# A change to a kernel

A Trainium2 kernel in raw Bass for eight cores. Each change is traced through the code before it is run; then its result is given, and at the end why.

## The inputs

From the reference program:

~~~python
kernel_name = 'mk_recurrent_d1_jaxref_1024_3e0338'
def setup_inputs(seed: int = 0):
    np.random.seed(seed)
    _w = jnp.asarray
    def _L0_attn_setup():
        import jax, jax.numpy as jnp
        import numpy as np
        B, S, D = (8, 2048, 1024)
        key = jax.random.key(seed)
        k1, k2, k3, k4 = jax.random.split(key, 4)
        return {'hidden_states': jax.random.normal(k1, (B, S, D), dtype=jnp.float32), 'w_dec_attn': jax.random.normal(k2, (D, D), dtype=jnp.float32), 'w_out': jax.random.normal(k3, (D, 2 * D), dtype=jnp.float32) * 0.02, 'b_out': jnp.zeros((D,), dtype=jnp.float32)}
    _L0_attn_in = _L0_attn_setup()
    def _L0_ffn_setup():
        import jax, jax.numpy as jnp
        import numpy as np
        HIDDEN = 1024
        INTER = 4096
        N_EXPERTS = 8
        TOP_K = 2
        INIT_STD = 0.02
        key = jax.random.key(seed)
        ks = jax.random.split(key, 6)
        x = jax.random.normal(ks[0], (2, 1024, HIDDEN), dtype=jnp.float32)
        Wg = jax.random.normal(ks[1], (N_EXPERTS, HIDDEN), dtype=jnp.float32) * INIT_STD
        W1 = jax.random.normal(ks[2], (N_EXPERTS, HIDDEN, INTER), dtype=jnp.float32) * INIT_STD
        b1 = jnp.zeros((N_EXPERTS, INTER), dtype=jnp.float32)
        W2 = jax.random.normal(ks[3], (N_EXPERTS, INTER, HIDDEN), dtype=jnp.float32) * INIT_STD
        b2 = jnp.zeros((N_EXPERTS, HIDDEN), dtype=jnp.float32)
        return {'x': x, 'Wg': Wg, 'W1': W1, 'b1': b1, 'W2': W2, 'b2': b2}
    _L0_ffn_in = _L0_ffn_setup()
    _d = {
        "L0_attn_hidden_states": _L0_attn_in["hidden_states"],
        "L0_attn_w_dec_attn": _L0_attn_in["w_dec_attn"],
        "L0_attn_w_out": _L0_attn_in["w_out"],
        "L0_attn_b_out": _L0_attn_in["b_out"],
        "L0_ffn_Wg": _L0_ffn_in["Wg"],
        "L0_ffn_W1": _L0_ffn_in["W1"],
        "L0_ffn_b1": _L0_ffn_in["b1"],
        "L0_ffn_W2": _L0_ffn_in["W2"],
        "L0_ffn_b2": _L0_ffn_in["b2"],
    }
    _x0 = _d["L0_attn_hidden_states"]
    _d["L0_attn_hidden_states"] = jax.random.normal(jax.random.fold_in(jax.random.key(seed), 1), (2, 8192, 1024), dtype=_x0.dtype)
    del _x0
    return _d
~~~

## The kernel

This version passes the check below. Parts that the changes do not touch are left out, as marked.

~~~python
from contextlib import ExitStack
import numpy as np
import ml_dtypes
import concourse.bass as bass
import concourse.mybir as mybir
from concourse.bass_utils import run_bass_kernel_spmd
F32 = mybir.dt.float32
BF16 = mybir.dt.bfloat16
I32 = mybir.dt.int32
U8 = mybir.dt.uint8
AF = mybir.ActivationFunctionType
ALU = mybir.AluOpType
AX = mybir.AxisListType
D = 1024
NE = 8
S = 8192
TQ = 2048
NQT = 16
NEG = -3.0e38
KB = 1024
NB = 24
WID = [128 if b % 3 == 1 else 256 for b in range(NB)]
TILE0 = [sum(WID[:b]) // 128 for b in range(NB + 1)]
NTILE = TILE0[NB]
NSLOT = NTILE * 128
NPC = 32
NWROW = NE * 16 * 128
UNITS = [(c2, qt) for c2 in range(8) for qt in range(2 * c2, NQT)]
NU = len(UNITS)
PAIR_U0 = [min(u for u in range(NU) if UNITS[u][0] == c) for c in range(8)] + [NU]
def n_chunks(u):
    c2, qt = UNITS[u]
    return 1 if qt == 2 * c2 else 2
def is_last(u):
    c2, qt = UNITS[u]
    return qt // 2 == c2
def _plan():
    order, unit = [(c, j) for c in range(2) for j in (1, 2, 3)], [-1] * 6
    of7 = [(c, j) for c in (14, 15) for j in (1, 2, 3)]
    for p in range(7):
        u0, n = PAIR_U0[p], 16 - 2 * p
        if p < 6:
            order += [(c, j) for c in (2 * p + 2, 2 * p + 3) for j in (1, 2, 3)]
            unit += [u0 + i * (n - 2) // 6 for i in range(6)]
        if p >= 4:
            order += of7[2 * (p - 4):2 * (p - 4) + 2]
            unit += [u0 + (n - 2 if p < 6 else 0) + i for i in range(2)]
    return order, unit
ORDER, BEGIN = _plan()
NFIRST = NQT + 6
NXT = NQT + len(ORDER)
READY = [NQT + 1 + max(i for i, (c, _) in enumerate(ORDER) if c // 2 == p) for p in range(8)]
def key_tiles(u):
    return [NQT + i for i, at in enumerate(BEGIN) if at == u]
def build_nc():
    nc = bass.Bass("TRN2", target_bir_lowering=False)
    def din(name, shape, dt=F32):
        return nc.dram_tensor(name, shape, dt, kind="ExternalInput").ap()
    def scratch(name, shape, dt=BF16):
        return nc.dram_tensor(name, shape, dt, kind="Internal").ap()
    d_xq, d_xk = din("xq", [TQ, D]), din("xk", [S - TQ, D])
    d_mask = din("masks", [2, 128, 512], BF16)
    d_wdec, d_wout = din("w_dec", [8, 128, D]), din("w_out", [16, 128, D])
    d_bout, d_wg = din("b_out", [1, D]), din("WgT", [128, 64])
    d_w1, d_w2 = din("W1r", [NWROW + 128, 2048]), din("W2r", [NWROW + 128, 2048])
# ... lines 66 to 69 left out
    d_y = nc.dram_tensor("y", [TQ, D], F32, kind="ExternalOutput").ap()
    d_xs, d_os = scratch("x_sorted", [NSLOT, D]), scratch("o_sorted", [NSLOT, D])
    d_xT, d_xn = scratch("xT_own", [128, NQT * D]), scratch("xn_own", [128, NQT * D])
    d_ctx = scratch("ctx_own", [TQ, D])
    with ExitStack() as stack:
        e = stack.enter_context
        def sem(name):
            return e(nc.semaphore(name))
        rA = e(nc.sbuf_tensor("rA", [128, 32 * KB], U8))
        rB = e(nc.sbuf_tensor("rB", [128, 32 * KB], U8))
        rC = e(nc.sbuf_tensor("rC", [128, 64 * KB], U8))
        rD = e(nc.sbuf_tensor("rD", [128, 64 * KB], U8))
        idb = e(nc.sbuf_tensor("idb", [128, 128], BF16))
        cb = e(nc.sbuf_tensor("cb", [128, 256], BF16))
        cf = e(nc.sbuf_tensor("cf", [128, 64], F32))
        masks = e(nc.sbuf_tensor("masks_sb", [128, 1024], BF16))
        wgT = e(nc.sbuf_tensor("wgT", [128, 64], BF16))
        stats = e(nc.sbuf_tensor("stats", [128, 64], F32))
        nm = e(nc.sbuf_tensor("nm", [128, 128], F32))
        alpha = e(nc.sbuf_tensor("alpha", [128, 128], F32))
        rsum = e(nc.sbuf_tensor("rsum", [128, 128], F32))
        lsum = e(nc.sbuf_tensor("lsum", [128, 32], F32))
        pbuf = e(nc.sbuf_tensor("pbuf", [128, 2 * 1024], BF16))
        ptb = e(nc.sbuf_tensor("ptb", [128, 1024], BF16))
        cnb = e(nc.sbuf_tensor("cnb", [128, 1024], BF16))
        slot1 = e(nc.sbuf_tensor("slot1", [128, 16], I32))
        slot2 = e(nc.sbuf_tensor("slot2", [128, 16], I32))
        widx = e(nc.sbuf_tensor("widx", [128, NB * 16], I32))
        zero = cnb
        gw = e(nc.sbuf_tensor("gw", [128, 32], F32))
        b1s = e(nc.sbuf_tensor("b1s", [128, 96], F32))
        gate_b = e(nc.sbuf_tensor("gate_b", [128, 128], BF16))
        def part(r, lo, size, dt):
            return r[:, lo:lo + size].bitcast(dt)
        xT = part(rA, 0, 32 * KB, BF16)
        q_fm = part(rB, 0, 32 * KB, BF16)
        ctx = part(rC, 0, 64 * KB, F32)
        wdec = part(rC, 16 * KB, 16 * KB, BF16)
        xn_tm = part(rC, 32 * KB, 32 * KB, BF16)
        h_sb = [part(rC, 0, 16 * KB, BF16), part(rB, 0, 16 * KB, BF16)]
        wout = [part(rB, (16 + i * 2) * KB, 2 * KB, BF16) for i in range(8)]
        wout += [part(rC, i * 2 * KB, 2 * KB, BF16) for i in range(8)]
        xg = [part(rA, 12 * KB, 4 * KB, BF16), part(rC, 44 * KB, 4 * KB, BF16)]
        ost = [part(rC, 20 * KB + i * 2 * KB, 2 * KB, BF16) for i in range(4)]
        c_at = [(rD, c % 4 * 16 * KB) for c in range(14)] + [(rC, 0), (rC, 16 * KB)]
        kfm = [part(r, lo, 8 * KB, BF16) for r, lo in c_at]
        ktm = [part(r, lo + 8 * KB, 8 * KB, BF16) for r, lo in c_at]
        xst = [part(rD, (32 + i * 4) * KB, 4 * KB, F32) for i in range(4)]
        xst += [part(rC, i * 4 * KB, 4 * KB, F32) for i in range(4)]
        xst += [part(rA, i * 4 * KB, 4 * KB, F32) for i in range(3)]
        ring = [part(rA, (16 + i * 4) * KB, 4 * KB, BF16) for i in range(4)]
        ring += [part(rC, (32 + i * 4) * KB, 4 * KB, BF16) for i in range(3)]
        ring += [part(rD, (32 + i * 4) * KB, 4 * KB, BF16) for i in range(8)]
        ring += [part(rD, i * 4 * KB, 4 * KB, BF16) for i in range(8)]
        ring += [part(rA, i * 4 * KB, 4 * KB, BF16) for i in range(3)]
        ring += [part(rC, 16 * KB, 4 * KB, BF16), part(rC, 28 * KB, 4 * KB, BF16)]
        ring += [part(rC, (48 + i * 4) * KB, 4 * KB, BF16) for i in range(4)]
# ... lines 127 to 130 left out
        f_ctx = [part(rD, (56 + i * 2) * KB, 2 * KB, BF16) for i in range(4)]
        f_cT = [part(rA, (16 + i * 2) * KB, 2 * KB, BF16) for i in range(2)]
        f_gT = part(rA, 20 * KB, 4 * KB, BF16)
        f_b2, f_bo = part(rA, 24 * KB, 2 * KB, BF16), part(rA, 26 * KB, 2 * KB, BF16)
        f_th = [part(rC, (32 + i * 2) * KB, 2 * KB, BF16) for i in range(2)]
        f_sg = [part(rC, (36 + i * 2) * KB, 2 * KB, BF16) for i in range(2)]
# ... lines 137 to 145 left out
        rst, tie, thr1, thr2 = cf_r[:, 0:128], cf_r[:, 128:256], cf_r[:, 256:272], cf_r[:, 272:280]
        pairs_of, place40, count24 = cf_r[:, 280:312], cf_r[:, 312:352], cf_r[:, 352:376]
        own24, first8 = cf_r[:, 376:400], cf_r[:, 400:408]
        def xs_at(i):
            return (i % 8, i // 8 + 1) if i < NFIRST else (8 + (i - NFIRST) % 3, (i - NFIRST) // 3 + 1)
        psS = e(nc.psum_tensor("psS", [128, 2048], F32))
        psX = e(nc.psum_tensor("psX", [128, 1024], F32))
        psT = e(nc.psum_tensor("psT", [128, 1024], BF16))
        psK = e(nc.psum_tensor("psK", [128, 1024], BF16))
        TK = [psT, psK]
        HB = [psT[:, :].bitcast(F32), psK[:, :].bitcast(F32)]
        psO = [psS[:, 0:1024], psS[:, 1024:2048], psX[:, :]]
        l_c, l_k, l_wg = sem("l_c"), sem("l_k"), sem("l_wg")
        l_wdec = [sem("l_wdec0"), sem("l_wdec1")]
        l_x = [sem(f"l_x{i}") for i in range(11)]
        l_own = [sem("l_own0"), sem("l_own1")]
        l_w = [sem(f"l_w{i}") for i in range(NPC)]
        l_xg, l_b1 = [sem("l_xg0"), sem("l_xg1")], sem("l_b1")
        l_wo, l_fc = sem("l_wo"), sem("l_fc")
        l_f = [sem(f"l_f{i}") for i in range(4)]
        l_fx, l_o = [sem(f"l_fx{i}") for i in range(4)], [sem(f"l_o{i}") for i in range(4)]
        o_fill, o_sc, o_xT, o_xn, o_ctx = (sem(n) for n in ("o_fill", "o_sc", "o_xT", "o_xn", "o_ctx"))
        o_os = [sem(f"o_os{i}") for i in range(4)]
        o_y = [sem(f"o_y{i}") for i in range(4)]
        t_xT, t_q, t_lg, t_rt, t_gT = (sem(n) for n in ("t_xT", "t_q", "t_lg", "t_rt", "t_gT"))
        t_s, t_p, t_pv = sem("t_s"), sem("t_p"), sem("t_pv")
        t_h, t_w, t_o = sem("t_h"), sem("t_w"), sem("t_o")
        t_cT, t_out, t_yb = sem("t_cT"), sem("t_out"), sem("t_yb")
        v_step, v_zero, v_var, v_xT = sem("v_step"), sem("v_zero"), sem("v_var"), sem("v_xT")
        v_mask, v_gd, v_cnt, v_gT, v_slot, v_widx = (
            sem(n) for n in ("v_mask", "v_gd", "v_cnt", "v_gT", "v_slot", "v_widx"))
        v_nm, v_cx, v_cn, v_b1 = sem("v_nm"), sem("v_cx"), sem("v_cn"), sem("v_b1")
        v_o, v_cT, v_y, v_out = sem("v_o"), sem("v_cT"), sem("v_y"), sem("v_out")
        a_step, a_xn, a_q, a_ge = sem("a_step"), sem("a_xn"), sem("a_q"), sem("a_ge")
        a_e, a_p, a_h, a_ta, a_si = sem("a_e"), sem("a_p"), sem("a_h"), sem("a_ta"), sem("a_si")
        block = e(nc.Block())
        @block.sync
        def _(sp):
            def load_x(i):
                sl, turn = xs_at(i)
                if turn > 1:
                    sp.wait_ge(a_xn, i - 7 if i < NFIRST else i - 2)
                src = d_xq[i * 128:(i + 1) * 128, :] if i < 16 else d_xk[(3 * ORDER[i - 16][0] + ORDER[i - 16][1] - 1) * 128:
                                                                         (3 * ORDER[i - 16][0] + ORDER[i - 16][1]) * 128, :]
                sp.dma_start(out=xst[sl], in_=src).then_inc(l_x[sl], 16)
            load_x(0)
            sp.dma_start(out=cf[:, :], in_=d_cf[:, 0:64]).then_inc(l_c, 16)
            sp.dma_start(out=idb[:, :], in_=d_idb).then_inc(l_c, 16)
            for i in range(1, 4):
                load_x(i)
# ... lines 196 to 202 left out
            for i in range(16, NFIRST):
                load_x(i)
            sp.wait_ge(v_xT, 2)
            for c in range(2):
                sp.dma_start(out=ktm[c][:, 0:1024], in_=xn_tm[:, c * 1024:(c + 1) * 1024]).then_inc(l_own[0], 16)
                sp.dma_start(out=kfm[c][:, 0:1024], in_=xT[:, c * 1024:(c + 1) * 1024]).then_inc(l_own[0], 16)
            sp.wait_ge(v_xT, 8)
            sp.dma_start(out=d_xT[:, 0:8192], in_=xT[:, 0:8192]).then_inc(o_xT, 16)
            sp.wait_ge(t_q, 16)
            sp.wait_ge(t_lg, 8)
            sp.wait_ge(o_xT, 16)
            sp.wait_ge(l_own[0], 64)
            for i in key_tiles(0) + key_tiles(1):
                load_x(i)
            sp.wait_ge(a_xn, 16)
            sp.dma_start(out=d_xn, in_=xn_tm).then_inc(o_xn, 16)
            sp.wait_ge(v_xT, 16)
            sp.dma_start(out=d_xT[:, 8192:16384], in_=xT[:, 8192:16384]).then_inc(o_xT, 16)
            def load_own(p):
                for c in (2 * p, 2 * p + 1):
                    sp.dma_start(out=ktm[c][:, 0:1024], in_=d_xn[:, c * 1024:(c + 1) * 1024]).then_inc(l_own[p % 2], 16)
                    sp.dma_start(out=kfm[c][:, 0:1024], in_=d_xT[:, c * 1024:(c + 1) * 1024]).then_inc(l_own[p % 2], 16)
            def load_xg(b):
                if b >= 2:
                    sp.wait_ge(t_h, 32 * (b - 1))
                sp.dma_start_transpose(out=xg[b % 2][:, 0:8 * WID[b]].rearrange("p (c n) -> p c n", c=8),
                                       in_=d_xs[TILE0[b] * 128:TILE0[b + 1] * 128, :]).then_inc(l_xg[b % 2], 16)
            for u in range(NU):
                if u + 2 < NU:
                    for i in key_tiles(u + 2):
                        load_x(i)
                if u == 4:
                    sp.wait_ge(a_xn, NFIRST)
                    sp.wait_ge(v_widx, 1)
                    sp.wait_ge(o_xn, 16)
                    sp.wait_ge(o_xT, 2 * 16)
                    load_own(1)
                for p in range(2, 7):
                    if u == PAIR_U0[p - 1] + 1:
                        sp.wait_ge(t_pv, PAIR_U0[p - 1])
                        load_own(p)
                if u == PAIR_U0[5] + 2:
                    sp.wait_ge(v_cn, 8)
                    sp.wait_ge(l_own[1], 3 * 64)
                    load_own(7)
                if u == 16:
                    sp.wait_ge(o_sc, 32 * 16)
                    sp.wait_ge(t_q, 32)
                    sp.wait_ge(t_lg, 16)
                    load_xg(0)
                    sp.dma_start(out=b1all, in_=d_b1).then_inc(l_b1, 16)
                if u == PAIR_U0[5] + 3:
                    sp.wait_ge(v_cn, 12)
                    load_xg(1)
                if is_last(u):
                    qt = UNITS[u][1]
                    sp.wait_ge(v_cn, qt + 1)
                    sp.dma_start(out=d_ctx[qt * 128:(qt + 1) * 128, :], in_=cnb[:, :]).then_inc(o_ctx, 16)
            def load_f(qt):
                sl = qt % 4
                sp.dma_start(out=f_xT[sl], in_=d_xT[:, qt * 1024:(qt + 1) * 1024]).then_inc(l_f[sl], 16)
                sp.dma_start(out=f_ctx[sl], in_=d_ctx[qt * 128:(qt + 1) * 128, :]).then_inc(l_f[sl], 16)
            def load_fx(qt):
                sp.dma_start(out=f_x[qt % 4], in_=d_xq[qt * 128:(qt + 1) * 128, :]).then_inc(l_fx[qt % 4], 16)
            for b in range(NB):
                if b + 2 < NB:
                    load_xg(b + 2)
                if b == NB - 1:
                    sp.wait_ge(t_h, NB * 32)
                    sp.wait_ge(o_ctx, NQT * 16)
                    for qt in range(4):
                        load_f(qt)
                    for qt in range(4):
                        load_fx(qt)
                for n in range(TILE0[b], TILE0[b + 1]):
                    sp.wait_ge(v_o, n + 1)
                    sp.dma_start(out=d_os[n * 128:(n + 1) * 128, :], in_=ost[n % 4]).then_inc(o_os[n % 4], 16)
            for qt in range(NQT):
                sl = qt % 4
                if qt >= 1 and qt + 3 < NQT:
                    sp.wait_ge(o_y[(qt - 1) % 4], 16 * ((qt - 1) // 4 + 1))
                    load_fx(qt + 3)
                if qt + 4 < NQT:
                    sp.wait_ge(t_out, qt + 1)
                    load_f(qt + 4)
# ... lines 288 to 292 left out
        def _(g):
            last_slot, last_w = g.to_reg(NSLOT - 1), g.to_reg(NWROW - 1)
            g.dma_start(out=wgT[:, :], in_=d_wg).then_inc(l_wg, 16)
            g.wait_ge(l_x[1], 16)
            for fc in range(8):
                g.dma_start(out=wdec[:, fc * 1024:(fc + 1) * 1024], in_=d_wdec[fc]).then_inc(l_wdec[fc // 4], 16)
            g.wait_ge(l_x[xs_at(NFIRST - 1)[0]], 16 * xs_at(NFIRST - 1)[1])
            g.wait_ge(v_zero, 1)
            nr = NSLOT // 128
            xs3 = d_xs.rearrange("(p r) d -> p r d", p=128)
            for i in range(6):
                lo, hi = nr * i // 6, nr * (i + 1) // 6
# ... lines 305 to 307 left out
            g.wait_ge(o_fill, 6 * 16)
            for tt in range(NQT):
                for sl in (slot1, slot2):
                    g.indirect_dma_start(
                        out=d_xs, out_offset=bass.IndirectOffsetOnAxis(ap=sl[:, tt:tt + 1], axis=0),
                        in_=xn_tm[:, tt * 1024:(tt + 1) * 1024], in_offset=None,
                        bounds_check=last_slot).then_inc(o_sc, 16)
            g.wait_ge(v_widx, 1)
            g.wait_ge(t_q, 32)
            g.wait_ge(t_lg, 16)
            g.wait_ge(o_xT, 2 * 16)
            def fetch(b, k):
                j = b * 16 + k % 16
                g.indirect_dma_start(
                    out=ring[k], out_offset=None, in_=d_w1 if k < 16 else d_w2,
                    in_offset=bass.IndirectOffsetOnAxis(ap=widx[:, j:j + 1], axis=0),
                    bounds_check=last_w, oob_is_err=False).then_inc(l_w[k], 16)
            for k in range(NPC):
                if k == 4:
                    g.wait_ge(v_cn, 12)
                elif k == 7:
                    g.wait_ge(t_pv, PAIR_U0[6])
                elif k == 15:
                    g.wait_ge(t_pv, PAIR_U0[7])
                elif k == 23:
                    g.wait_ge(a_xn, NXT)
                elif k == 26:
                    g.wait_ge(t_pv, NU)
                elif k == 28:
                    g.wait_ge(v_cn, NQT)
                fetch(0, k)
            for b in range(NB):
                if b == 2:
                    g.wait_ge(t_s, NU)
                    for fc in range(8):
                        g.dma_start(out=wout[fc], in_=d_wout[fc]).then_inc(l_wo, 16)
                for k in range(16):
                    if b + 1 < NB:
                        g.wait_ge(t_h, b * 32 + 2 * k + 2)
                        fetch(b + 1, k)
                    if b:
                        g.wait_ge(t_w, (b - 1) * 16 + k + 1)
                        fetch(b, 16 + k)
            g.wait_ge(t_h, NB * 32)
            g.wait_ge(t_w, (NB - 1) * 16)
            g.dma_start(out=f_b2[0:8, :], in_=d_b2).then_inc(l_fc, 16)
            g.dma_start(out=f_bo[0:1, :], in_=d_bout).then_inc(l_fc, 16)
            for fc in range(8, 16):
                g.dma_start(out=wout[fc], in_=d_wout[fc]).then_inc(l_wo, 16)
            g.wait_ge(t_w, NB * 16)
            for i in range(4):
                g.wait_ge(o_os[i], 16 * (NTILE // 4))
            for qt in range(NQT):
                if qt >= 4:
                    g.wait_ge(v_y, 2 * (qt - 3))
# ... lines 363 to 368 left out
        def _(t):
            def turn(i):
                t.wait_ge(a_xn, i + 1)
                if i < NFIRST:
                    bank = TK[i % 2]
                    if i >= 2:
                        t.wait_ge(v_xT, i - 1)
                else:
                    bank = psK
                    t.wait_ge(v_xT, i)
                if i < 16:
                    src = xn_tm[:, i * 1024:(i + 1) * 1024]
                else:
                    c, j = ORDER[i - 16]
                    src = ktm[c][:, j * 1024:(j + 1) * 1024]
                for fc in range(8):
                    x = t.transpose(bank[:, fc * 128:(fc + 1) * 128], src[:, fc * 128:(fc + 1) * 128], idb[:, :])
                x.then_inc(t_xT, 1)
# ... lines 387 to 389 left out
            for half in range(2):
                t.wait_ge(l_wdec[half], 4 * 16)
            for n in range(32):
                ts, fcp = divmod(n, 8)
                if fcp == 0:
                    t.wait_ge(v_xT, 4 * ts + 4)
                if n >= 4:
                    t.wait_ge(a_q, n - 3)
# ... lines 398 to 405 left out
                elif n < 16:
                    if n == 12:
                        t.wait_ge(l_wg, 16)
                    for qt in range(4 * (n - 12), 4 * (n - 12) + 4):
                        t.wait_ge(v_xT, qt + 1)
                        for fc in range(8):
                            x = t.matmul(psX[:, qt * 8:(qt + 1) * 8],
# ... lines 413 to 425 left out
            def scores(u, c):
                c2, qt = UNITS[u]
                if c >= n_chunks(u):
                    return
                if c == 0:
                    t.wait_ge(v_xT, READY[c2])
                    t.wait_ge(l_own[c2 % 2], 64 * (c2 // 2 + 1))
                    if u >= 2:
                        t.wait_ge(a_e, u - 1)
                keys = kfm[2 * c2 + c].rearrange("p (t c n) -> p t c n", t=4, c=8)
                for fc in range(8):
                    x = t.matmul(psS[:, (u % 2) * 1024 + c * 512:(u % 2) * 1024 + (c + 1) * 512],
                                 q_fm[:, fc * 2048 + qt * 128: fc * 2048 + (qt + 1) * 128],
                                 keys[:, :, fc, :], start=(fc == 0), stop=(fc == 7))
                if c == n_chunks(u) - 1:
                    x.then_inc(t_s, 1)
            def turn_p(u):
                t.wait_ge(a_e, u + 1)
                if u:
                    t.wait_ge(a_p, u)
                for k in range(4 * n_chunks(u)):
                    x = t.transpose(psT[:, k * 128:(k + 1) * 128],
                                    pbuf[:, (u % 2) * 1024 + k * 128:(u % 2) * 1024 + (k + 1) * 128], idb[:, :])
                x.then_inc(t_p, 1)
            def pv(u):
                c2, qt = UNITS[u]
                nk = 4 * n_chunks(u)
                t.wait_ge(a_p, u + 1)
                if u:
                    t.wait_ge(v_cx, u)
                else:
                    t.wait_ge(v_cnt, 1)
                for k in range(nk):
                    for dh in range(2):
                        x = t.matmul(psX[:, dh * 512:(dh + 1) * 512], ptb[:, k * 128:(k + 1) * 128],
                                     ktm[2 * c2 + k // 4][:, (k % 4) * 1024 + dh * 512:
                                                          (k % 4) * 1024 + (dh + 1) * 512],
                                     start=(k == 0), stop=(k == nk - 1))
                x.then_inc(t_pv, 1)
            t.wait_ge(a_q, 32)
            scores(0, 0)
            scores(0, 1)
            for u in range(NU):
                new = key_tiles(u - 1) if u else []
                if u + 1 < NU:
                    scores(u + 1, 0)
                turn_p(u)
                if u + 1 < NU:
                    scores(u + 1, 1)
                for i in new[0:1]:
                    turn(i)
                pv(u)
                for i in new[1:]:
                    turn(i)
            def first(b, ich):
                wid, k = WID[b], ich // 2
                if ich == 0:
                    t.wait_ge(l_xg[b % 2], 16 * (b // 2 + 1))
                if ich % 2 == 0:
                    t.wait_ge(l_w[k], 16 * (b + 1))
                m = b * 32 + ich
                if m >= 2:
                    t.wait_ge(a_h, m - 1)
                elif m == 0:
                    t.wait_ge(a_p, NU)
                    t.wait_ge(v_xT, NXT)
                for fc in range(8):
                    x = t.matmul(HB[ich % 2][:, 0:wid],
                                 ring[k][:, fc * 256 + (ich % 2) * 128: fc * 256 + (ich % 2 + 1) * 128],
                                 xg[b % 2][:, fc * wid:(fc + 1) * wid], start=(fc == 0), stop=(fc == 7))
                x.then_inc(t_h, 1)
            def second(b, ich):
                wid, ntt, n = WID[b], WID[b] // 128, 16 + ich // 2
                if ich % 2 == 0:
                    t.wait_ge(l_w[n], 16 * (b + 1))
                t.wait_ge(a_h, b * 32 + ich + 1)
                for k in range(ntt):
                    tile = TILE0[b] + k
                    if ich == 0:
                        if tile >= 3:
                            t.wait_ge(v_o, tile - 2)
                        else:
                            t.wait_ge(v_cx, NU)
                    for dh in range(2):
                        x = t.matmul(psO[tile % 3][:, dh * 512:(dh + 1) * 512],
                                     h_sb[b % 2][:, ich * wid + k * 128: ich * wid + (k + 1) * 128],
                                     ring[n][:, (ich % 2) * 1024 + dh * 512:(ich % 2) * 1024 + (dh + 1) * 512],
                                     start=(ich == 0), stop=(ich == 31))
                    if ich == 31 and k < ntt - 1:
                        x.then_inc(t_o, 1)
                if ich % 2 == 1:
                    x.then_inc(t_w, 1)
            for ich in range(32):
                first(0, ich)
            for b in range(NB):
                for i in range(34):
                    if b == NB - 1 and i == 4:
                        t.wait_ge(a_h, NB * 32)
                        for qt in range(NQT):
                            x = t.transpose(TK[qt // 8][0:8, qt % 8 * 128:(qt % 8 + 1) * 128],
                                            gate_b[:, qt * 8:(qt + 1) * 8], idb[:, :])
                            if qt % 8 == 7:
                                x.then_inc(t_gT, 1)
                    if b + 1 < NB and i < 32:
                        first(b + 1, i)
                    if i >= 2:
                        second(b, i - 2)
            def turn_c(qt):
                sl = qt % 2
                t.wait_ge(l_f[qt % 4], 32 * (qt // 4 + 1))
                if qt >= 2:
                    t.wait_ge(v_cT, qt - 1)
                else:
                    t.wait_ge(v_gT, qt + 1)
                for fc in range(8):
                    x = t.transpose(TK[sl][:, fc * 128:(fc + 1) * 128], f_ctx[qt % 4][:, fc * 128:(fc + 1) * 128],
                                    idb[:, :])
                x.then_inc(t_cT, 1)
            turn_c(0)
            t.wait_ge(l_wo, 16 * 16)
            t.wait_ge(l_fc, 2 * 16)
            t.wait_ge(v_o, NTILE)
            for qt in range(NQT):
                sl = qt % 2
                if qt >= 2:
                    t.wait_ge(a_ta, qt - 1)
                if qt + 1 < NQT:
                    turn_c(qt + 1)
                if qt:
# ... lines 555 to 558 left out
                x.then_inc(t_yb, 1)
                for src in range(2):
                    if src:
                        t.wait_ge(v_cT, qt + 1)
                    lhs = f_cT[sl] if src else f_xT[qt % 4]
                    for fc in range(8):
                        for dh in range(2):
                            t.matmul(psS[:, sl * 1024 + dh * 512: sl * 1024 + (dh + 1) * 512],
# ... lines 567 to 574 left out
        def _(v):
            steps = [0]
            def step(inst):
                inst.then_inc(v_step, 1)
                steps[0] += 1
                v.wait_ge(v_step, steps[0])
            def stat(i):
                so = (i % 4) * 16
                sl, turn = xs_at(i)
                v.wait_ge(l_x[sl], 16 * turn)
                if i >= 4:
                    v.wait_ge(a_xn, i - 3)
                step(v.bn_stats(stats[:, so:so + 6], xst[xs_at(i)[0]][:, 0:512]))
                step(v.bn_stats(stats[:, so + 6:so + 12], xst[xs_at(i)[0]][:, 512:1024]))
                step(v.bn_aggr(stats[:, so + 12:so + 14], stats[:, so:so + 12]))
                v.tensor_tensor(stats[:, so + 12:so + 14], stats[:, so + 12:so + 14], mp1, ALU.mult).then_inc(v_var, 1)
            def evac(i):
                v.wait_ge(t_xT, i + 1)
                bank = TK[i % 2] if i < NFIRST else psK
                if i < 16:
                    v.tensor_copy(xT[:, i * 1024:(i + 1) * 1024], bank[:, :]).then_inc(v_xT, 1)
                else:
                    c, j = ORDER[i - 16]
                    v.tensor_copy(kfm[c][:, j * 1024:(j + 1) * 1024], bank[:, :]).then_inc(v_xT, 1)
            v.memset(zero[:, :], 0.0).then_inc(v_zero, 1)
            step(v.memset(alpha[:, :], 0.0))
# ... lines 601 to 605 left out
            def arr(k):
                return rt[:, k * 128:(k + 1) * 128]
            def te(a):
                return a.rearrange("p (t e) -> p t e", e=8)
            def by_t(a):
                return a.unsqueeze(2).to_broadcast([128, 16, 8])
# ... lines 612 to 627 left out
            step(v.tensor_copy(L, psX[:, 0:128]))
            def choose(src, m, r, oh):
                step(v.reduce_max(m, te(src), axis=AX.X))
                step(v.tensor_tensor(te(eq), te(src), by_t(m), ALU.is_ge))
                step(v.tensor_tensor(eq, eq, tie, ALU.mult))
                step(v.reduce_max(r, te(eq), axis=AX.X))
                step(v.tensor_tensor(te(oh), te(eq), by_t(r), ALU.is_equal))
# ... lines 635 to 658 left out
            def grid(n, m):
                return big[:, 0:n * m].rearrange("p (n m) -> p n m", m=m)
            def rows_of(a, n, m):
                return a.unsqueeze(2).to_broadcast([128, n, m])
            def cols_of(a, n, m):
                return a.unsqueeze(1).to_broadcast([128, n, m])
# ... lines 665 to 711 left out
            def tables():
# ... lines 713 to 728 left out
                step(v.scalar_tensor_tensor(w5, ebf2.unsqueeze(2).to_broadcast([128, NB, 16]), 2048.0,
                                            pidx.unsqueeze(1).to_broadcast([128, NB, 16]), ALU.mult, ALU.add))
                v.tensor_scalar_min(widx[:, :], wide[:, 0:16 * NB], cf[:, 4:5]).then_inc(v_widx, 1)
            def softmax(u):
                c2, qt = UNITS[u]
                k = qt * 8 + c2
                sc = psS[:, (u % 2) * 1024:(u % 2) * 1024 + 512 * n_chunks(u)]
                v.wait_ge(t_s, u + 1)
                if is_last(u):
                    dg = sc[:, 512 * (n_chunks(u) - 1):512 * n_chunks(u)]
                    step(v.tensor_tensor(dg, dg, masks[:, 0:512] if qt == 0 else masks[:, 512:1024], ALU.add))
                mx = lsum[:, 16 + u % 2:17 + u % 2]
                step(v.reduce_max(mx, sc, axis=AX.X))
                if c2 == 0:
                    v.tensor_scalar_mul(nm[:, k:k + 1], mx, -1.0).then_inc(v_nm, 1)
                else:
                    v.scalar_tensor_tensor(nm[:, k:k + 1], mx, -1.0, nm[:, k - 1:k], ALU.mult, ALU.min).then_inc(v_nm, 1)
            def rescale(u):
                c2, qt = UNITS[u]
                k = qt * 8 + c2
                c_t = ctx[:, qt * 1024:(qt + 1) * 1024]
                v.wait_ge(t_pv, u + 1)
                if c2 == 0:
                    if qt == 0:
                        v.wait_ge(a_xn, NFIRST)
                    elif qt == 4:
                        v.wait_ge(t_q, 32)
                    elif qt == 8:
                        v.wait_ge(o_sc, 32 * 16)
                        v.wait_ge(o_xn, 16)
                        v.wait_ge(l_own[0], 64)
                    v.tensor_copy(c_t, psX[:, :]).then_inc(v_cx, 1)
                else:
                    v.scalar_tensor_tensor(c_t, c_t, alpha[:, k:k + 1], psX[:, :], ALU.mult, ALU.add).then_inc(v_cx, 1)
                if is_last(u):
                    step(v.tensor_tensor_scan(lsum[:, 0:c2 + 1], alpha[:, qt * 8:k + 1], rsum[:, qt * 8:k + 1], 0.0,
                                              ALU.mult, ALU.add))
                    step(v.reciprocal(lsum[:, 8:9], lsum[:, c2:c2 + 1]))
                    v.wait_ge(v_cx, u + 1)
                    if qt:
                        v.wait_ge(o_ctx, 16 * qt)
                    else:
                        v.wait_ge(o_fill, 6 * 16)
                    v.tensor_scalar_mul(cnb[:, :], c_t, lsum[:, 8:9]).then_inc(v_cn, 1)
            v.wait_ge(l_k, 4 * 16)
            softmax(0)
            for u in range(NU):
                new = key_tiles(u - 1) if u else []
                if u + 1 < NU:
                    softmax(u + 1)
                if u == 0:
                    tables()
                for i in key_tiles(u):
                    stat(i)
                for i in new[0:1]:
                    evac(i)
                rescale(u)
                for i in new[1:]:
                    evac(i)
            def b1_of(b):
                hot = stats[:, 0:8]
                step(v.tensor_scalar(hot, iota8, ebf[:, b:b + 1], None, ALU.is_equal))
                step(v.tensor_tensor(b1tmp.rearrange("p (i e) -> p i e", e=8), b1all.rearrange("p (i e) -> p i e", e=8),
                                     hot.unsqueeze(1).to_broadcast([128, 32, 8]), ALU.mult))
                if b >= 3:
                    v.wait_ge(a_h, 32 * (b - 2))
                v.reduce_sum(b1s[:, (b % 3) * 32:(b % 3 + 1) * 32], b1tmp.rearrange("p (i e) -> p i e", e=8),
                             axis=AX.X).then_inc(v_b1, 1)
                v.wait_ge(v_b1, b + 1)
            v.wait_ge(l_b1, 16)
            v.wait_ge(t_p, NU)
            b1_of(0)
            b1_of(1)
            for b in range(NB):
                if b + 2 < NB:
                    b1_of(b + 2)
                if b == NB - 1:
                    for half in range(2):
                        v.wait_ge(t_gT, half + 1)
                        v.tensor_copy(f_gT[0:8, half * 1024:(half + 1) * 1024], TK[half][0:8, :]).then_inc(v_gT, 1)
                for k in range(WID[b] // 128):
                    n = TILE0[b] + k
                    if WID[b] == 256 and k == 0:
                        v.wait_ge(t_o, TILE0[b] - b + 1)
                    else:
                        v.wait_ge(t_w, (b + 1) * 16)
                    if n >= 4:
                        v.wait_ge(o_os[n % 4], 16 * (n // 4))
                    v.tensor_copy(ost[n % 4], psO[n % 3]).then_inc(v_o, 1)
            def evac_c(qt):
                sl = qt % 2
                v.wait_ge(t_cT, qt + 1)
                if qt >= 2:
                    v.wait_ge(t_out, qt - 1)
                v.tensor_copy(f_cT[sl], TK[sl][:, :]).then_inc(v_cT, 1)
            evac_c(0)
            for qt in range(NQT):
                sl, sf = qt % 2, qt % 4
                if qt + 1 < NQT:
                    evac_c(qt + 1)
                v.wait_ge(t_yb, qt + 1)
# ... lines 830 to 842 left out
        def _(s):
            steps = [0]
            def step(inst):
                inst.then_inc(a_step, 1)
                steps[0] += 1
                s.wait_ge(a_step, steps[0])
            def norm(i):
# ... lines 850 to 857 left out
                else:
# ... lines 859 to 862 left out
                    elif 4 <= c < 14:
                        s.wait_ge(t_pv, PAIR_U0[c // 2 - 1])
                    elif c >= 14:
                        s.wait_ge(v_cn, 8)
                s.activation(dst, xst[xs_at(i)[0]], AF.Identity, scale=var, bias=nb).then_inc(a_xn, 1)
            s.wait_ge(l_c, 2 * 16)
            for i in range(5):
# ... lines 870 to 880 left out
            def softmax(u):
                c2, qt = UNITS[u]
                k = qt * 8 + c2
                w = 512 * n_chunks(u)
                s.wait_ge(v_nm, u + 1)
                if c2:
                    s.activation(alpha[:, k:k + 1], nm[:, k - 1:k], AF.Exp, scale=-1.0, bias=nm[:, k:k + 1])
                if u >= 2:
                    s.wait_ge(t_p, u - 1)
                s.activation(pbuf[:, (u % 2) * 1024:(u % 2) * 1024 + w], psS[:, (u % 2) * 1024:(u % 2) * 1024 + w],
                             AF.Exp, bias=nm[:, k:k + 1], accum_out=rsum[:, k:k + 1]).then_inc(a_e, 1)
            def copy_p(u):
                w = 512 * n_chunks(u)
                s.wait_ge(t_p, u + 1)
                if u:
                    s.wait_ge(t_pv, u)
                s.copy(ptb[:, 0:w], psT[:, 0:w]).then_inc(a_p, 1)
            softmax(0)
            for u in range(NU):
# ... lines 900 to 904 left out
            for b in range(NB):
                s.wait_ge(v_b1, b + 1)
                if b == 0:
                    s.wait_ge(t_pv, NU)
                elif b == 1:
                    s.wait_ge(t_s, NU)
                else:
                    s.wait_ge(t_w, (b - 1) * 16)
                for ich in range(32):
                    s.wait_ge(t_h, b * 32 + ich + 1)
                    s.activation(h_sb[b % 2][:, ich * WID[b]:(ich + 1) * WID[b]], HB[ich % 2][:, 0:WID[b]], AF.Gelu,
                                 bias=b1s[:, (b % 3) * 32 + ich:(b % 3) * 32 + ich + 1]).then_inc(a_h, 1)
            s.wait_ge(t_w, NB * 16)
            for qt in range(NQT):
                sl = qt % 2
# ... lines 920 to 927 left out
    def arr(name):
        return np.ascontiguousarray(np.asarray(inputs[name]), dtype=np.float32)
    def rows(w):
        out = np.zeros((NWROW + 128, 2048), dtype=np.float32)
        out[:NWROW] = w.reshape(NWROW, 2048)
        return out
# ... lines 934 to 968 left out
    for core in range(8):
# ... lines 970 to 982 left out
def kernel(**inputs):
    if "full" not in _nc_cache:
        _nc_cache["full"] = build_nc()
    nc = _nc_cache["full"]
    in_maps = _host_inputs(inputs)
    res = run_bass_kernel_spmd(nc, in_maps, core_ids=list(range(8)))
    out = np.empty((2, S, D), dtype=np.float32)
    for core in range(8):
        s, m = core // 4, core % 4
        out[s].reshape(16, 4, 128, D)[:, m] = res.results[core]["y"].reshape(16, 128, D)
    return out
~~~

## The check

Each version is built for the chip and then run in the instruction-level simulator with its race detector on. The run must end, and the outputs must be finite and agree with the reference within bounds. A version can fail by a data race, a semaphore race, a deadlock, NaN or inf, wrong values, a read of memory that it has not written, or a refusal by the build. The simulator fills memory that was never written with NaN and refuses most reads of bytes that still belong to an earlier tile.

## Change 1, to the kernel above

~~~diff
--- before.py
+++ after.py
@@ -50,6 +50,8 @@
 NFIRST = NQT + 6
 NXT = NQT + len(ORDER)
 READY = [NQT + 1 + max(i for i, (c, _) in enumerate(ORDER) if c // 2 == p) for p in range(8)]
+X_UNITS = [40, 41]
+DONE = {u: NQT + sum(1 for at in BEGIN if at < u) for u in X_UNITS}
 def key_tiles(u):
     return [NQT + i for i, at in enumerate(BEGIN) if at == u]
 def build_nc():
@@ -110,6 +112,8 @@
         wout = [part(rB, (16 + i * 2) * KB, 2 * KB, BF16) for i in range(8)]
         wout += [part(rC, i * 2 * KB, 2 * KB, BF16) for i in range(8)]
         xg = [part(rA, 12 * KB, 4 * KB, BF16), part(rC, 44 * KB, 4 * KB, BF16)]
+        xr0 = [part(rA, (28 + i * 2) * KB, 2 * KB, BF16) for i in range(2)]
+        xr = [ptb[:, :], cnb[:, :]]
         ost = [part(rC, 20 * KB + i * 2 * KB, 2 * KB, BF16) for i in range(4)]
         c_at = [(rD, c % 4 * 16 * KB) for c in range(14)] + [(rC, 0), (rC, 16 * KB)]
         kfm = [part(r, lo, 8 * KB, BF16) for r, lo in c_at]
@@ -160,7 +164,8 @@
         l_x = [sem(f"l_x{i}") for i in range(11)]
         l_own = [sem("l_own0"), sem("l_own1")]
         l_w = [sem(f"l_w{i}") for i in range(NPC)]
-        l_xg, l_b1 = [sem("l_xg0"), sem("l_xg1")], sem("l_b1")
+        l_xr, l_b1 = [sem("l_xr0"), sem("l_xr1")], sem("l_b1")
+        t_xg, v_xg = sem("t_xg"), sem("v_xg")
         l_wo, l_fc = sem("l_wo"), sem("l_fc")
         l_f = [sem(f"l_f{i}") for i in range(4)]
         l_fx, l_o = [sem(f"l_fx{i}") for i in range(4)], [sem(f"l_o{i}") for i in range(4)]
@@ -222,11 +227,11 @@
                 for c in (2 * p, 2 * p + 1):
                     sp.dma_start(out=ktm[c][:, 0:1024], in_=d_xn[:, c * 1024:(c + 1) * 1024]).then_inc(l_own[p % 2], 16)
                     sp.dma_start(out=kfm[c][:, 0:1024], in_=d_xT[:, c * 1024:(c + 1) * 1024]).then_inc(l_own[p % 2], 16)
-            def load_xg(b):
-                if b >= 2:
-                    sp.wait_ge(t_h, 32 * (b - 1))
-                sp.dma_start_transpose(out=xg[b % 2][:, 0:8 * WID[b]].rearrange("p (c n) -> p c n", c=8),
-                                       in_=d_xs[TILE0[b] * 128:TILE0[b + 1] * 128, :]).then_inc(l_xg[b % 2], 16)
+            def load_xr(n):
+                sl = n % 2
+                if n >= 4:
+                    sp.wait_ge(t_xg, n - 1)
+                sp.dma_start(out=xr[sl], in_=d_xs[n * 128:(n + 1) * 128, :]).then_inc(l_xr[sl], 16)
             for u in range(NU):
                 if u + 2 < NU:
                     for i in key_tiles(u + 2):
@@ -249,11 +254,9 @@
                     sp.wait_ge(o_sc, 32 * 16)
                     sp.wait_ge(t_q, 32)
                     sp.wait_ge(t_lg, 16)
-                    load_xg(0)
+                    for k in range(2):
+                        sp.dma_start(out=xr0[k], in_=d_xs[k * 128:(k + 1) * 128, :]).then_inc(l_xr[k], 16)
                     sp.dma_start(out=b1all, in_=d_b1).then_inc(l_b1, 16)
-                if u == PAIR_U0[5] + 3:
-                    sp.wait_ge(v_cn, 12)
-                    load_xg(1)
                 if is_last(u):
                     qt = UNITS[u][1]
                     sp.wait_ge(v_cn, qt + 1)
@@ -264,9 +267,13 @@
                 sp.dma_start(out=f_ctx[sl], in_=d_ctx[qt * 128:(qt + 1) * 128, :]).then_inc(l_f[sl], 16)
             def load_fx(qt):
                 sp.dma_start(out=f_x[qt % 4], in_=d_xq[qt * 128:(qt + 1) * 128, :]).then_inc(l_fx[qt % 4], 16)
+            sp.wait_ge(t_pv, NU)
+            sp.wait_ge(o_ctx, NQT * 16)
+            load_xr(2)
             for b in range(NB):
                 if b + 2 < NB:
-                    load_xg(b + 2)
+                    for n in range(TILE0[b + 2], TILE0[b + 3]):
+                        load_xr(n)
                 if b == NB - 1:
                     sp.wait_ge(t_h, NB * 32)
                     sp.wait_ge(o_ctx, NQT * 16)
@@ -323,7 +330,9 @@
                     in_offset=bass.IndirectOffsetOnAxis(ap=widx[:, j:j + 1], axis=0),
                     bounds_check=last_w, oob_is_err=False).then_inc(l_w[k], 16)
             for k in range(NPC):
-                if k == 4:
+                if k == 3:
+                    g.wait_ge(t_xg, 2)
+                elif k == 4:
                     g.wait_ge(v_cn, 12)
                 elif k == 7:
                     g.wait_ge(t_pv, PAIR_U0[6])
@@ -462,11 +471,31 @@
                                                           (k % 4) * 1024 + (dh + 1) * 512],
                                      start=(k == 0), stop=(k == nk - 1))
                 x.then_inc(t_pv, 1)
+            def turn_x(b, k):
+                n = TILE0[b] + k
+                if b == 0:
+                    src = xr0[k]
+                    t.wait_ge(l_xr[k], 16)
+                else:
+                    src = xr[n % 2]
+                    t.wait_ge(l_xr[n % 2], 16 * (n // 2 + 1))
+                    t.wait_ge(v_xg, n)
+                    if n == 2:
+                        t.wait_ge(a_p, NU)
+                for fc in range(8):
+                    if b == 0:
+                        to = psK[:, fc * 128:(fc + 1) * 128]
+                    else:
+                        to = TK[fc // 4][:, (4 + fc % 4) * 128:(5 + fc % 4) * 128]
+                    x = t.transpose(to, src[:, fc * 128:(fc + 1) * 128], idb[:, :])
+                x.then_inc(t_xg, 1)
             t.wait_ge(a_q, 32)
             scores(0, 0)
             scores(0, 1)
             for u in range(NU):
                 new = key_tiles(u - 1) if u else []
+                if u - 1 in X_UNITS:
+                    t.wait_ge(v_xg, X_UNITS.index(u - 1) + 1)
                 if u + 1 < NU:
                     scores(u + 1, 0)
                 turn_p(u)
@@ -477,10 +506,13 @@
                 pv(u)
                 for i in new[1:]:
                     turn(i)
+                if u in X_UNITS:
+                    t.wait_ge(v_xT, DONE[u])
+                    turn_x(0, X_UNITS.index(u))
             def first(b, ich):
                 wid, k = WID[b], ich // 2
                 if ich == 0:
-                    t.wait_ge(l_xg[b % 2], 16 * (b // 2 + 1))
+                    t.wait_ge(v_xg, TILE0[b + 1])
                 if ich % 2 == 0:
                     t.wait_ge(l_w[k], 16 * (b + 1))
                 m = b * 32 + ich
@@ -517,6 +549,8 @@
                     x.then_inc(t_w, 1)
             for ich in range(32):
                 first(0, ich)
+                if ich == 16:
+                    turn_x(1, 0)
             for b in range(NB):
                 for i in range(34):
                     if b == NB - 1 and i == 4:
@@ -528,6 +562,8 @@
                                 x.then_inc(t_gT, 1)
                     if b + 1 < NB and i < 32:
                         first(b + 1, i)
+                    if b + 2 < NB and i in (8, 20) and (i - 8) // 12 < WID[b + 2] // 128:
+                        turn_x(b + 2, (i - 8) // 12)
                     if i >= 2:
                         second(b, i - 2)
             def turn_c(qt):
@@ -770,6 +806,19 @@
                     else:
                         v.wait_ge(o_fill, 6 * 16)
                     v.tensor_scalar_mul(cnb[:, :], c_t, lsum[:, 8:9]).then_inc(v_cn, 1)
+            def evac_x(b, k):
+                n = TILE0[b] + k
+                dst = xg[b % 2][:, 0:8 * WID[b]].rearrange("p (c n) -> p c n", c=8)[:, :, k * 128:(k + 1) * 128]
+                v.wait_ge(t_xg, n + 1)
+                if b == 0:
+                    v.tensor_copy(dst, psK[:, :].rearrange("p (c n) -> p c n", c=8)).then_inc(v_xg, 1)
+                else:
+                    if b >= 2 and k == 0:
+                        v.wait_ge(t_h, 32 * (b - 1))
+                    for half in range(2):
+                        x = v.tensor_copy(dst[:, half * 4:half * 4 + 4, :],
+                                          TK[half][:, 512:1024].rearrange("p (c n) -> p c n", c=4))
+                    x.then_inc(v_xg, 1)
             v.wait_ge(l_k, 4 * 16)
             softmax(0)
             for u in range(NU):
@@ -785,6 +834,8 @@
                 rescale(u)
                 for i in new[1:]:
                     evac(i)
+                if u in X_UNITS:
+                    evac_x(0, X_UNITS.index(u))
             def b1_of(b):
                 hot = stats[:, 0:8]
                 step(v.tensor_scalar(hot, iota8, ebf[:, b:b + 1], None, ALU.is_equal))
@@ -799,9 +850,12 @@
             v.wait_ge(t_p, NU)
             b1_of(0)
             b1_of(1)
+            evac_x(1, 0)
             for b in range(NB):
                 if b + 2 < NB:
                     b1_of(b + 2)
+                    for k in range(WID[b + 2] // 128):
+                        evac_x(b + 2, k)
                 if b == NB - 1:
                     for half in range(2):
                         v.wait_ge(t_gT, half + 1)
~~~

### Trace

1. The hunks, in the diff's order.
 - New constants `X_UNITS = [40, 41]` and `DONE`.
 - Buffers `xr0` (rA 28..32 KB, two 2 KB tiles) and `xr` (aliases of `ptb` and `cnb`).
 - Semaphores `l_xr`, `t_xg` and `v_xg` replace `l_xg`.
 - SP: `load_xr(n)` replaces the DMA transpose; tiles 0 and 1 load into `xr0` at u=16; the load of block 1 at `PAIR_U0[5] + 3` goes; after the units, two waits and `load_xr(2)`; in block b, the tiles of b+2.
 - GpSimd: `fetch(0, 3)` waits on `t_xg` 2.
 - PE: `turn_x` into psK (b=0), or into columns 512..1023 of psT and psK (b≥1); a `v_xg` wait at u=41 and 42; `first` waits on `v_xg`.
 - DVE: `evac_x` copies into `xg`, at u=40 and 41, then before block 0 and in each block.

2. Constants. Pairs have 16, 14, 12, 10, 8, 6, 4, 2 units, so `PAIR_U0` = 0, 16, 30, 42, 52, 60, 66, 70, 72 and NU = 72. BEGIN has six entries of -1 and six for each of pairs 0, 1 and 2; the latest of these is 38, the next is 42. Both `DONE` values are 16 + 24 = 40. `TILE0` = 0, 2, 3, 5, 7, 8, ..., with NTILE = 40.

3. Is psK free for `turn_x(0, 0)`? Key tile 39 (BEGIN 38) turns at u=39, and its evacuation makes `v_xT` 40, which PE awaits. The next key tile turns at u=43. At u=41 PE awaits `v_xg` 1 before the second transpose, and at u=42 `v_xg` 2. DVE reaches `evac_x(0, 0)` after `rescale(40)`; its earlier `softmax(41)` needs scores issued in PE's u=40 iteration. Neither an overwrite nor a cycle appears.

4. Is rA 28..32 KB free and written first? At u=16 SP has awaited `v_widx`, `o_xT` 32, `o_sc`, `t_q` 32 and `t_lg` 16, so xT has been saved and consumed. `ring[3]` is the same 4 KB; `g.wait_ge(t_xg, 2)` holds its fetch behind both transposes. `xg[0]` at rA 12..16 KB inherits these waits through `l_xr` and `t_xg`.

5. `xg[1]` is rC 44..48 KB, the ctx of qt 11. The removed `v_cn` 12 wait guarded it. Its writer is now DVE itself, after `rescale(61)` and every other rescale; DVE's own later waits, on `v_step` and `v_cx`, put that earlier read behind it.

6. `xr` slots. `load_xr(2)` writes `ptb` after `t_pv` 72, so pv(71) has read it. `load_xr(3)` writes `cnb` after `o_ctx` 256, so the last ctx store has read it. Tile 4 returns to `ptb` after `t_xg` 3 (tile 2 turned); tile 5 to `cnb` after `t_xg` 4; tile 39 after `t_xg` 38. The semaphores count 16 for `xr0`, then 32 for tiles 2 and 3, 48 for tiles 4 and 5, equal to `16 * (n // 2 + 1)`. Each increment is issued after the preceding wait on that semaphore was met, so two DMAs never share one in flight.

7. Can the block loop lock? `turn_x(1, 0)` follows `first(0, 16)`; its load needs no FFN work. DVE signals `b1_of(0)` and `b1_of(1)` before `evac_x(1, 0)`, so the Gelu stream runs. In b=0, tile 3 turns at i=8 and tile 4 at i=20; SP loads tile 4 after `t_xg` 3. In b=1, SP reaches tile 5 after `v_o` 2, which needs `t_w` 16 from block 0, finished before PE's b=1. `second(1, 0)` needs `v_o` for earlier tiles only, and DVE has no wait that depends on it before those. A middle block such as b=10 has the same order. The last turn is block 23's in b=21. No cycle.

8. `xg` reuse. `evac_x(b, 0)` awaits `t_h` 32(b-1), so `first(b-2)` has ended before its half is overwritten. `first(b, 0)` awaits `v_xg` = `TILE0[b+1]`; for b=23 that is 40. Two-part evacuation increments on its second copy, and the DVE queue is FIFO with the second copy starting after the first's drain.

9. Operand rules. A bf16 transpose into bf16 PSUM with unit-step 128-column runs starting on 4-byte words lands whole pairs; DVE reads PSUM in bf16, which is allowed. Both pass.

10. Does the bank sharing lose data? psT is 1024 bf16 = 2 KB, exactly one bank, and so is psK. `HB[i][:, 0:wid]` with wid 256 is bytes 0..1023; `turn_x` writes bytes 1024..2047. Byte ranges are disjoint. A transpose clears the bank's has_written bits, but each `first` group has stopped before PE issues it, so no sum is lost.

11. Does disjointness by bytes suffice between engines? The Trainium skill's PSUM page says no: TensorE writes, ScalarE reads and VectorE reads of one bank × quadrant collide even at disjoint columns, raise an error and mostly return wrong data to the reader. It asks for guarding by bank. So the waits have to order whole banks.

12. At `turn_x(1, 0)`: `first(0, 16)` awaited `a_h` 15, which means Gelus 0..14 are done. `turn_x` awaits `l_xr[0]` 32, `v_xg` 2 and `a_p` 72, none on `a_h`. ACT still has ich 15 (`HB[1]`, psK) and ich 16 (`HB[0]`, psT) to read. PE writes `TK[0]` for fc 0..3 and `TK[1]` for fc 4..7. Gelu 16 becomes ready at `t_h` 17, just as PE starts on psT. Nothing orders the two.

13. On the other side, `evac_x(1, 0)` reads psT and then psK after `t_xg` 3. PE goes on to `first(0, 17)` into psK, awaiting only `a_h` 16, then `first(0, 18)` into psT, awaiting `a_h` 17. Neither awaits `v_xg` 3; that wait comes only at `first(1, 0)`. So DVE's PSUM reads are unordered with PE writes and with ACT's Gelu reads of the same banks. Each later block repeats this at i=8 and i=20.

14. Did the older lines close this by design? Before, PE wrote one HB bank while ACT read the other, with `a_h` m-1 guarding reuse. The new transposes enter both banks at once, outside that guard. The b=0 transposes do not share this fault: psK has no other user at units 40 and 41.

15. Parts of `_host_inputs`, `norm` and `tables` are left out; the finding rests on none of them.

16. Weighing: slots, counts, aliases and progress all close. The fault left is the unordered sharing of psT and psK, first met at `turn_x(1, 0)` against Gelu 15 and 16, then at `evac_x(1, 0)` against `first(0, 17)`. The missing order holds on every schedule. The forecast is a data race by PSUM bank conflict; the reservation is that the byte ranges never overlap, so a detector by bytes alone would let it pass.

Verdict before the run: it fails with a data race (chance of passing: 24 in 100).

### Result

The version failed with a data race.

~~~text
PsumBankConflict: PSUM bank conflict (core 0): Activation READ(psK) and the earlier PE WRITE(psK) both use PSUM bank 7, partitions 0-31, and nothing orders them: the earlier instruction is PE instruction #3778 and engine Activation is only synchronized with PE instructions through #3762.
Prior Instruction I-6668 :  PE Matmult out=[dt.bfloat16@psK_set+896:[[1024, 128], [1, 128]]] in=[dt.bfloat16@idb_set:[[128, 128], [1, 128]], dt.bfloat16@ptb_set+896:[[1024, 128], [1, 128]]] start_tensor_calc=True stop_tensor_calc=True is_transpose=True tile_size=(128, 128) tile_position=(0, 0)  update:S[t_xg]++1
Current Instruction I-22007 : ACT Activation out=[dt.bfloat16@rC_set+3840:[[32768, 128], [1, 256]]] in=[dt.float32@psK_set:[[512, 128], [1, 256]], dt.float32@b1s_set+15:[[96, 128], [1, 1]], 1, 0] func=ActivationFunctionType.Gelu  update:S[a_h]++1
~~~

## Trying a fix

Steps 12 and 13 found this. PE #3778 is the last transpose of `turn_x(1, 0)`, reading `ptb`; the Activation is Gelu 15 (`b1s` +15), synchronized only through #3762. The transposes need `psK` after its Gelu, and the next `first` must wait for `evac_x`.

~~~diff
--- before.py
+++ after.py
@@ -483,10 +483,7 @@
                     if n == 2:
                         t.wait_ge(a_p, NU)
+                    t.wait_ge(a_h, 16 if b == 1 else 32 * (b - 1) + 8 + 12 * k)
                 for fc in range(8):
-                    if b == 0:
-                        to = psK[:, fc * 128:(fc + 1) * 128]
-                    else:
-                        to = TK[fc // 4][:, (4 + fc % 4) * 128:(5 + fc % 4) * 128]
-                    x = t.transpose(to, src[:, fc * 128:(fc + 1) * 128], idb[:, :])
+                    x = t.transpose(psK[:, fc * 128:(fc + 1) * 128], src[:, fc * 128:(fc + 1) * 128], idb[:, :])
                 x.then_inc(t_xg, 1)
             t.wait_ge(a_q, 32)
@@ -514,4 +511,8 @@
                 if ich == 0:
                     t.wait_ge(v_xg, TILE0[b + 1])
+                elif b == 0 and ich == 17:
+                    t.wait_ge(v_xg, 3)
+                elif 0 < b < NB - 1 and ich in (9, 21) and (ich - 9) // 12 < WID[b + 1] // 128:
+                    t.wait_ge(v_xg, TILE0[b + 1] + (ich - 9) // 12 + 1)
                 if ich % 2 == 0:
                     t.wait_ge(l_w[k], 16 * (b + 1))
@@ -811,13 +812,7 @@
                 dst = xg[b % 2][:, 0:8 * WID[b]].rearrange("p (c n) -> p c n", c=8)[:, :, k * 128:(k + 1) * 128]
                 v.wait_ge(t_xg, n + 1)
-                if b == 0:
-                    v.tensor_copy(dst, psK[:, :].rearrange("p (c n) -> p c n", c=8)).then_inc(v_xg, 1)
-                else:
-                    if b >= 2 and k == 0:
-                        v.wait_ge(t_h, 32 * (b - 1))
-                    for half in range(2):
-                        x = v.tensor_copy(dst[:, half * 4:half * 4 + 4, :],
-                                          TK[half][:, 512:1024].rearrange("p (c n) -> p c n", c=4))
-                    x.then_inc(v_xg, 1)
+                if b >= 2 and k == 0:
+                    v.wait_ge(t_h, 32 * (b - 1))
+                v.tensor_copy(dst, psK[:, :].rearrange("p (c n) -> p c n", c=8)).then_inc(v_xg, 1)
             v.wait_ge(l_k, 4 * 16)
             softmax(0)
~~~

Every turn follows an even `first`, so `psK` is the bank due next. `a_h` 16, or 32(b-1)+8+12k, ends its previous Gelu; the `v_xg` wait ends the DVE read before `first` 17, 9 or 21. `psT` is no longer touched. DVE reaches each `evac_x` after the earlier block's copies, so no cycle is seen. The remaining risk is a left-out use of `ptb` or `cnb`, or an alias that this conflict hid. Chance of passing: 82 in 100.

The patched version passed the check.

The pass confirms that the added order satisfies the detector, not a chip, where it was not run. The `a_h` wait and the `v_xg` waits cure both directions, though no run tested either alone. Given up is the half-bank sharing: an odd `first` now waits for the copy. "after the earlier block's copies" is false for `evac_x(1, 0)` and block 2's, which precede every `ost` copy. "Every turn follows an even `first`" is false for block 0's two turns, which follow `pv(40)` and `pv(41)` and need no new wait; it holds for the others. No other printed place needs mending.

## Why change 1 failed

The deciding rule is in the Trainium skill's PSUM page and in the message: engines are kept apart per bank × 32-partition quadrant, not per byte. Before the change, `a_h` m-1 and `t_h` passed each whole bank between PE and ACT, its only users there.

On a chip (not run) an overlap would harm: the page measured PSUM_COLLISION and wrong reads, even at disjoint columns.

The trace in hindsight. The forecast was right, by the true cause. Steps 11 and 12 decided it.

Step 7 is false in "`second(1, 0)` needs `v_o` for earlier tiles only": its tile is 2, below 3, so it awaits `v_cx` NU and no `v_o`; the finding of no cycle stands.

Step 8 is false in "the second copy starting after the first's drain": the Trainium skill's Vector page says an op that is not held starts earlier and that DRAIN is no visibility fence. Both copies start at quadrant 0 and have no pointer scalar, so the second is not held. The patched version has one copy.

Step 13 is false in "Each later block repeats this at i=8 and i=20": a block of width 128 turns one tile, at i=8 only.

The result settles step 16's doubt: the detector goes by bank and 32 partitions. Step 13's second fault, `evac_x` reading both banks unordered, was reported by no run; the patched version orders the read of psK and drops that of psT.

To carry over. When a change adds an access to a PSUM bank that another engine reads or writes, even at columns that nothing else uses, check that accesses by different engines to one bank and quadrant are ordered, reads against reads included. Here that means from the last reader to the new write and from the new evacuation to the next write.
